# A change to a kernel

A Trainium2 kernel in raw Bass. Each change is traced through the code before it is run; then its result is given, and at the end why.

## The inputs

From the reference program:

~~~python
kernel_name = 'mk_decoder_postln_d1_seqx_r8_835e7f'
~~~

The reference program's inputs, by name, type and shape:

~~~text
x: float32 [8, 256, 128]
ctx_1024: float32 [8, 256, 128]
mask_BxS2_bf1: bool [8, 256]
L0_attn_w_in: float32 [384, 128]
L0_attn_w_out: float32 [128, 128]
L0_attn_beta: float32 [16, 11]
L0_xattn_Wq: float32 [128, 128]
L0_xattn_bq: float32 [128]
L0_xattn_Wk: float32 [128, 128]
L0_xattn_bk: float32 [128]
L0_xattn_Wv: float32 [128, 128]
L0_xattn_bv: float32 [128]
L0_xattn_Wp: float32 [128, 128]
L0_xattn_bp: float32 [128]
L0_ffn_Wr: float32 [128, 8]
L0_ffn_W1: float32 [8, 128, 512]
L0_ffn_W3: float32 [8, 128, 512]
L0_ffn_W2: float32 [8, 512, 128]
~~~

## The kernel

This version passes the check below. Parts that the changes do not touch are left out, as marked.

~~~python
from contextlib import ExitStack
import numpy as np
import concourse.bass as bass
from concourse import mybir
ALU = mybir.AluOpType
ACT = mybir.ActivationFunctionType
AX = mybir.AxisListType
F32 = mybir.dt.float32
BF16 = mybir.dt.bfloat16
U32 = mybir.dt.uint32
U8 = mybir.dt.uint8
P = 128
NB, S, D = 8, 256, 128
T = NB * S
NT = S // P
H, DH = 16, 8
M = 11
SC = float(np.float32(DH ** -0.5))
E, K, F = 8, 2, 512
CAP = 640
CT = CAP // P
FT = F // P
HALF = CAP // 2
ROW = D + 2
NROWS = E * CAP
EPS = 1e-5
CLAMP = 10000.0
FAR = 1.0e6
NOWHERE = 1 << 20
# ... lines 30 to 35 stand in the diff
DC = 4
DT = T // P // DC
X_BUFS = 4
R2 = float(np.sqrt(2.0))
# ... lines 40 to 43 left out
MASK_ROW = PRODS * DH
# ... lines 45 to 49 left out
def constants():
# ... lines 51 to 53 left out
    inv = (1.0 / np.float32(10000.0) ** (np.arange(0, DH, 2, dtype=np.float32) / np.float32(DH))).astype(np.float32)
    fr = np.outer(np.arange(S, dtype=np.float32), inv).astype(np.float32)
    ang = np.concatenate([fr, fr], axis=1).T[p % DH]
# ... lines 57 to 66 left out
def build(nc, x_d, ctx_d, mrow_d, mcol_d, beta_d, wa_d, bias_d, brow_d, wr_d, w1_d, w3_d, w2_d, const_d, dest_d,
          rows_d, out_d):
    ctx = ExitStack()
    with ctx:
        def sb(name, shape, dt=F32):
            return ctx.enter_context(nc.sbuf_tensor(name, shape, dt))
        def sem(name):
            return ctx.enter_context(nc.semaphore(name))
# ... lines 75 to 77 left out
        xe_d = dram("xe_scratch", [NROWS, ROW])
        yb_d = dram("y_scratch", [K * T, D])
        banks = [ctx.enter_context(nc.psum_tensor(f"bank{i}", [P, 512], F32)) for i in range(2)]
        pairs = [ctx.enter_context(nc.psum_tensor(f"pair{i}", [P, 1024], F32)) for i in range(3)]
        BK = [banks[0][:, :], banks[1][:, :]] + [pairs[i // 2][:, 512 * (i % 2):512 * (i % 2) + 512] for i in range(6)]
# ... lines 83 to 87 left out
        betas = sb("betas", [P, M])
# ... lines 89 to 107 left out
        feat = [sb(f"feat{i}", [P, M, 2, S]) for i in range(2)]
# ... lines 109 to 113 left out
        wbd = [sb(f"wbd{i}", [P, M, P]) for i in range(2)]
        oT = sb("oT", [P, S])
# ... lines 116 to 128 left out
        mx = [sb(f"mx{i}", [P, NT, H]) for i in range(2)]
# ... lines 130 to 132 left out
        pr = [sq[:, :, :].rearrange("p a (g s) -> p (a g) s", g=2), sb("pr1", [P, 4, S])]
        vp = [sb(f"vp{i}", [P, NT, H, 32]) for i in range(2)]
        ot = sb("ot", [P, 16, 32])
        on = sb("on", [P, 16, 32])
        rden = sb("rden", [P, 16, 2])
        odn = sb("odn", [P, 512])
# ... lines 139 to 146 left out
        lg = sb("lg", [P, NT, E])
        v8 = sb("v8", [P, NT, 8])
        i8 = sb("i8", [P, NT, 8], U32)
        idf = sb("idf", [P, NT, K])
        oh = sb("oh", [P, NT, K, E])
        ohs = sb("ohs", [P, NT, E], BF16)
        cnt = [sb(f"cnt{i}", [P, E], BF16) for i in range(2)]
        ohsum = sb("ohsum", [P, E], BF16)
        dv = sb("dv", [P, NT])
        ev = sb("ev", [P, NT])
        ev1 = sb("ev1", [P, NT])
        pm = sb("pm", [P, NT * K, E])
        pos = sb("pos", [P, NT * K])
        over = sb("over", [P, NT * K])
        slf = sb("slf", [P, NT * K])
        slot = [sb(f"slot{i}", [P, NT * K], U32) for i in range(2)]
        xp = [sb(f"xp{i}", [P, NT, K, ROW]) for i in range(2)]
# ... lines 164 to 167 left out
        xe = [carve(feat[i], 0, CT * ROW) for i in range(2)] + [half_words(qb[2])[:, 0:CT * ROW]]
        xe = [t.rearrange("p (c r) -> p c r", c=CT) for t in xe]
        xeT = [carve(feat[i], 700, CAP) for i in range(2)]
        hid = [carve(feat[i], 1400, FT * CAP).rearrange("p (f c) -> p f c", f=FT) for i in range(2)]
        ye = [carve(feat[i], 4000, CT * D).rearrange("p (c d) -> p c d", c=CT) for i in range(2)]
        sil = [carve(feat[i], 4700, HALF) for i in range(2)]
        w1 = [wbd[i][:, 0:4, :].rearrange("p m n -> p (m n)") for i in range(2)] + [half_words(kb[2])[:, 0:F]]
        w3 = [wbd[i][:, 4:8, :].rearrange("p m n -> p (m n)") for i in range(2)] + [half_words(kb[2])[:, F:2 * F]]
        w2 = [carve(feat[i], 5100, F) for i in range(2)] + [half_words(kb[2])[:, 2 * F:3 * F]]
        w2 = [t.rearrange("p (f d) -> p f d", f=FT) for t in w2]
        def spare(tile, at):
            return half_words(tile)[:, at * DT * D:(at + 1) * DT * D].rearrange("p (t d) -> p t d", d=D)
        yl = [[spare(qb[k], c) for k in range(K)] for c in range(DC)]
# ... lines 181 to 185 left out
        rstdd = sb("rstdd", [P, 16])
        PRE = {NB: 2, NB + 1: 2}
        PRE_N = sum(PRE.values())
        assert PRE_N % 2 == 0 and PRE_N <= NSLOT
# ... lines 190 to 195 stand in the diff
            return 0 if n + E_LAG >= NSLOT * NB and n % 2 else 2
        def before(pair, n):
            return max([j + 1 for j in range(n) if pair(j) == pair(n)], default=0)
        names = {}
        def s_(name):
            if name not in names:
                names[name] = sem(name)
            return names[name]
        par = lambda b: b % 2
        def fl(b, m):
            return feat[par(b)][:, m].rearrange("p a s -> p (a s)")
# ... lines 207 to 210 left out
        def _(sp):
# ... lines 212 to 230 left out
            def pack(b):
                qd, kd = qb[b % QK_BUFS], kb[b % QK_BUFS]
                if b == 0:
                    sp.wait_ge(s_("qk_rows"), 32 * QK_BUFS)
                    sp.wait_ge(s_("maskb_set"), 1)
                if b >= QK_BUFS:
                    sp.wait_ge(s_("e_mm"), NSLOT * (b - QK_BUFS + 1))
                sp.wait_ge(s_(f"parts_out{par(b)}"), PUTS * (b // 2 + 1))
                for w, dst in enumerate((qd, kd)):
                    src = packed_d[b, w].rearrange("(h d) r s -> h (d r) s", d=DH).rearrange("h p s -> p h s")
                    sp.dma_start(dst[0:MASK_ROW, :, :], src).then_inc(s_(f"packed{b % QK_BUFS}"), 16)
                sp.dma_start(qd[MAX_ROW:MAX_ROW + 3, :, :].rearrange("p h s -> p (h s)"), rows_d[3:6, :]) \
                    .then_inc(s_(f"packed{b % QK_BUFS}"), 16)
                sp.dma_start(kd[MASK_ROW:MASK_ROW + 1, :, :], maskb[b:b + 1, None, :].to_broadcast([1, H, S])) \
                    .then_inc(s_(f"packed{b % QK_BUFS}"), 16)
# ... lines 246 to 264 left out
            sp.wait_ge(s_("qk_cleared"), 2 * QK_BUFS)
# ... lines 266 to 270 left out
            def put_max(b):
                sp.wait_ge(s_("mT_ev"), b + 1)
                sp.wait_ge(s_("m_mm"), NSLOT * (b + 1))
                for r in range(3):
                    sp.dma_start(qb[b % QK_BUFS][MAX_ROW + r:MAX_ROW + r + 1, :, :], mT[par(b)][H * r:H * r + H, :]) \
                        .then_inc(s_(f"max_put{b % QK_BUFS}"), 16)
# ... lines 277 to 291 left out
            def load_w(e):
                if e == 2:
                    sp.wait_ge(s_("e_mm"), NSLOT * NB)
# ... lines 295 to 307 left out
            sp.wait_ge(s_("rows_out0"), 8 * NB * NT * K)
            sp.wait_ge(s_("rows_out1"), 8 * NB * NT * K)
# ... lines 310 to 326 left out
            sp.wait_ge(s_("xe_cleared"), 16 * (NROWS // (4 * P)))
            sp.wait_ge(s_("y_cleared"), 16 * (K * T // (4 * P)))
        @block.tensor
        def _(pe):
            b_T, b_Q, b_KV, b_V2, b_ST, b_O, b_R1, b_R2 = BK
            def mm(out, lhsT, rhs, start=True, stop=True):
                return pe.matmul(out, lhsT, rhs, start=start, stop=stop)
# ... lines 334 to 355 left out
            def x1_transpose(i):
                if 0 <= i + 1 - LAG < NB:
                    b = i + 1 - LAG
                    pe.wait_ge(s_("x1_done"), NT * (b + 1))
                    pe.wait_ge(s_("y_clip"), 2 * min(NB, b + LAG + 2))
# ... lines 361 to 376 stand in the diff
                    pe.wait_ge(s_("kvt_ev"), b)
                for t in range(NT):
                    for g in range(4):
                        ins = mm(b_ST[32 * g:32 * g + 32, 0:32 * M].rearrange("p (j v) -> p j v", j=M),
                                 val[par(b)][:, t, 32 * g:32 * g + 32],
                                 feat[par(b)][:, :, 1, t * P + 32 * g:t * P + 32 * g + 32], t == 0, t == NT - 1)
                ins.then_inc(s_("kv_mm"), 1)
            def project(b):
# ... lines 385 to 392 left out
                mm(b_Q[:, 0:S], wa[:, W_Q:W_Q + D], xT[:, :])
                for t in range(NT):
                    ins = mm(b_KV[:, t * 256:(t + 1) * 256], xT[:, t * P:(t + 1) * P], wa[:, W_KV:W_KV + 2 * D])
                ins.then_inc(s_("qkv_mm"), 1)
            def rope_project(b):
# ... lines 398 to 412 left out
                mm(b_R2[:, 0:S], wa[:, W_XQR:W_XQR + D], x1T[:, :]).then_inc(s_("rope_mm"), 1)
            def out_project(b):
                pe.wait_ge(s_("oT_ev"), b + 1)
# ... lines 416 to 419 left out
                for t in range(NT):
                    ins = mm(b_V2[:, t * P:(t + 1) * P], oT[:, t * P:(t + 1) * P], wa[:, W_O:W_O + D])
                ins.then_inc(s_("y_mm"), 1)
            def m_slot(n):
                b, k = divmod(n, NSLOT)
                c, hq = divmod(k, 4)
                if n == 0:
                    pe.wait_ge(s_("oT_ev"), NB)
# ... lines 428 to 432 left out
                if k == 0:
                    pe.wait_ge(s_(f"packed{b % QK_BUFS}"), 16 * 4 * (b // QK_BUFS + 1))
                if before(m_pair, n):
                    pe.wait_ge(s_("max_done"), before(m_pair, n))
                for g in range(4):
                    h = 4 * hq + g
                    ins = mm(pairs[m_pair(n)][:, g * S:(g + 1) * S], qb[b % QK_BUFS][:, h, c * P:(c + 1) * P],
                             kb[b % QK_BUFS][:, h, :])
# ... lines 441 to 451 stand in the diff
                x1_transpose(i)
                if 0 <= i < NB:
                    out_project(i)
                for n in pre_slots(i):
                    m_slot(n)
            od, gb = BK[0], BK[1]
            def max_transpose(b):
                pe.wait_ge(s_("nm_done"), b + 1)
                g_free(("mt", b))
                for c in range(NT):
                    ins = pe.transpose(gb[0:3 * H, :].bitcast(BF16)[:, c * P:(c + 1) * P],
                                       nm[:, c, :, :].rearrange("p r h -> p (r h)"), idb[:, :])
                ins.then_inc(s_("mT_mm"), 1)
            def e_slot(n):
                b, k = divmod(n, NSLOT)
                hq, kc = divmod(k, 2)
                if k == 0:
                    pe.wait_ge(s_(f"max_put{b % QK_BUFS}"), 48 * (b // QK_BUFS + 1))
                if before(e_pair, n):
                    pe.wait_ge(s_("exp_done"), before(e_pair, n))
                if e_pair(n) != 2:
                    pe.wait_ge(s_("max_done"), NSLOT * NB)
# ... lines 474 to 478 left out
            def pv_slot(n):
# ... lines 480 to 482 left out
                pe.wait_ge(s_("exp_done"), n + 1)
                if k == 0:
                    pe.wait_ge(s_("vp_set"), 2 * (b + 1))
                    if b >= 1:
                        pe.wait_ge(s_("od_read"), b)
# ... lines 488 to 490 left out
                ins.then_inc(s_("pv_mm"), 1)
# ... lines 492 to 499 left out
            def wp(b):
                pe.wait_ge(s_("odn_done"), b + 1)
                g_free(("wp", b))
                for t in range(NT):
                    for tt in range(2):
                        ins = mm(gb[:, t * P:(t + 1) * P], odn[:, tt * S + t * P:tt * S + (t + 1) * P],
                                 wa[:, W_XP + tt * D:W_XP + (tt + 1) * D], tt == 0, tt == 1)
                ins.then_inc(s_("wp_mm"), 1)
            def x2_transpose(b):
                pe.wait_ge(s_("x2_done"), NT * (b + 1))
                g_free(("x2t", b))
                for t in range(NT):
                    ins = pe.transpose(gb[:, t * P:(t + 1) * P], x2[:, b, t, :], ident)
                ins.then_inc(s_("x2T_mm"), 1)
            def logits(b):
                pe.wait_ge(s_("x2T_ev"), b + 1)
                g_free(("log", b))
                for t in range(NT):
                    ins = mm(gb[:, t * E:(t + 1) * E], x2T[:, t * P:(t + 1) * P], wr[:, :])
                ins.then_inc(s_("lg_mm"), 1)
            def positions(b):
                pe.wait_ge(s_("ohs_done"), b + 1)
                if b == 0:
                    pe.wait_ge(s_("cnt_done"), 1)
                else:
                    pe.wait_ge(s_("cnt_next"), b)
                g_free(("pos", b))
                for t in range(NT):
                    mm(gb[:, t * E:(t + 1) * E], trib[:, :], ohs[:, t, :], True, False)
                    if t == 1:
# ... lines 530 to 553 stand in the diff
                    pe.wait_ge(s_("pm_done"), NB)
                else:
                    pe.wait_ge(s_("xeT_ev"), 2 * e)
# ... lines 557 to 560 left out
            def hidden(n):
                e, k = divmod(n, 2 * FT)
                f, half = divmod(k, 2)
# ... lines 564 to 568 left out
                gu = pairs[n % 2]
                r = xeT[par(e)][:, half * HALF:(half + 1) * HALF]
                mm(gu[:, 0:HALF], w1[e % E_BUFS][:, f * P:(f + 1) * P], r)
                mm(gu[:, 512:512 + HALF], w3[e % E_BUFS][:, f * P:(f + 1) * P], r).then_inc(s_("gu_mm"), 1)
            def down(e, c):
# ... lines 574 to 578 left out
                for f in range(FT):
                    ins = mm(BK[6 + n % 2][:, 0:P], hid[par(e)][:, f, c * P:(c + 1) * P], w2[e % E_BUFS][:, f, :],
# ... lines 581 to 591 left out
                down(E - 1, c)
        @block.scalar
        def _(act):
# ... lines 595 to 605 stand in the diff
                    act.activation(sq[:, 0, :], fl(f, 1), ACT.Square, scale=0.5).then_inc(s_("sq2"), 1)
                    act.copy(val[par(f)][:, :, :],
                             b_KV.rearrange("p (t k n) -> p t k n", t=NT, k=2)[:, :, 1, :]).then_inc(s_("val_ev"), 1)
# ... lines 609 to 611 left out
                    act.activation(fl(f, 2), sq[:, 0, :], ACT.Identity, bias=minus1[:, :]).then_inc(s_("t2"), 1)
                if 0 <= f < NB:
                    act.wait_ge(s_("t2"), f + 1)
                    act.activation(sq[:, 1, :], fl(f, 2), ACT.Square, scale=R2).then_inc(s_("sq4"), 1)
# ... lines 616 to 621 stand in the diff
                    b = i + 1
                    act.wait_ge(s_("w_done"), b + 1)
                    for g in range(4):
                        act.copy(wbd[par(b)][32 * g:32 * g + 32, :, 32 * g:32 * g + 32], wq_[32 * g:32 * g + 32, :, :]) \
                            .then_inc(s_("wbd_set"), 1)
                if 0 <= i + 3 < NB:
# ... lines 628 to 633 left out
                    act.copy(xT[:, :], b_T[:, 0:S]).then_inc(s_("xT_ev"), 1)
                if 0 <= r + 1 < NB:
# ... lines 636 to 638 left out
                    act.copy(cT[:, :], b_T[:, S:2 * S]).then_inc(s_("cT_ev"), 1)
                    act.wait_ge(s_("x1T_mm"), r + 2)
                    act.copy(x1T[:, :], b_Q[:, 0:S]).then_inc(s_("x1T_ev"), 1)
                if 0 <= r < NB:
                    act.wait_ge(s_("rope_sum"), r + 1)
                    if r >= 2:
                        act.wait_ge(s_(f"parts_out{par(r)}"), PUTS * (r // 2))
                    act.copy(parts[par(r)][:, 0], rsum[:, :, :]).then_inc(s_("rope_hi"), 1)
# ... lines 647 to 659 stand in the diff
                m = n - E_LAG
                if 0 <= m < NSLOT * NB:
# ... lines 662 to 681 stand in the diff
                def take_xeT(e):
                    act.wait_ge(s_("xeT_mm"), 2 * e + 1)
                    act.copy(xeT[par(e)][:, 0:4 * P], BK[0][:, :]).then_inc(s_("xeT_ev"), 1)
                    act.wait_ge(s_("xeT_mm"), 2 * e + 2)
                    act.copy(xeT[par(e)][:, 4 * P:CAP], BK[1][:, 0:P]).then_inc(s_("xeT_ev"), 1)
                if e == 0:
                    take_xeT(0)
                for f in range(FT):
                    for half in range(2):
# ... lines 691 to 694 left out
                        act.activation(sil[n % 2], pairs[n % 2][:, 0:HALF], ACT.Silu).then_inc(s_("silu_done"), 1)
                        if e + 1 < E and 2 * f + half == CT + 1:
                            take_xeT(e + 1)
            for c in range(DC):
                act.wait_ge(s_("shift_done"), c + 1)
                for t in range(DT):
                    i = DT * c + t
                    act.activation(fin[c][:, t, :], fin[c][:, t, :], ACT.Identity, bias=shift[:, i:i + 1],
                                   scale=rstdd[:, i:i + 1]).then_inc(s_("fin_done"), 1)
        @block.vector
        def _(dve):
            b_T, b_Q, b_KV, b_V2, b_ST, b_O, b_R1, b_R2 = BK
            tt, ts, stt = dve.tensor_tensor, dve.tensor_scalar, dve.scalar_tensor_tensor
            chain = [0]
            def link(ins):
                chain[0] += 1
                ins.then_inc(s_("dve_chain"), 1)
                dve.wait_ge(s_("dve_chain"), chain[0])
            def keep(ins):
                chain[0] += 1
                ins.then_inc(s_("dve_chain"), 1)
                return chain[0]
            def need(at):
                dve.wait_ge(s_("dve_chain"), at)
            for i in range(2):
                dve.memset(feat[i][:, 0, :, :], 1.0)
                dve.memset(wbd[i][:, :, :], 0.0)
            link(dve.memset(on[:, :, :], 0.0))
            dve.memset(on[:, 0:8, BIAS_COL:BIAS_COL + 1], 1.0)
# ... lines 724 to 727 left out
            link(dve.tensor_copy(trib[:, :], cn[:, C_TRI:C_TRI + P]))
            need(chain[0])
            dve.wait_ge(s_("small_in"), 16 * 7)
            dve.wait_ge(s_("wa_in"), 16)
            sgn = cn[:, C_SGN:C_SGN + P]
            tt(wa[:, W_XQR:W_XQR + D], wa[:, W_XQR:W_XQR + D], sgn, ALU.mult).then_inc(s_("rot_signs"), 1)
            tt(wa[:, W_XKR:W_XKR + D], wa[:, W_XKR:W_XKR + D], sgn, ALU.mult).then_inc(s_("rot_signs"), 1)
# ... lines 735 to 741 stand in the diff
            link(ins)
            link(ts(tmask[:, :], mcol8[:, :], 1.0, None, ALU.mult))
            ts(maskb[:, :], mrow8[:, :], -1.0, MASKED, ALU.add, ALU.mult).then_inc(s_("maskb_set"), 1)
            def clip(b):
                dve.wait_ge(s_("qkv_mm"), b + 1)
                y = feat[par(b)]
                ts(y[:, 1, 0, :], b_Q[:, 0:S], 1.0 / SC, -1.0 / SC, ALU.min, ALU.max).then_inc(s_("y_clip"), 1)
                ts(y[:, 1, 1, :].rearrange("p (t n) -> p t n", t=NT),
                   b_KV.rearrange("p (t k n) -> p t k n", t=NT, k=2)[:, :, 0, :],
                   1.0 / SC, -1.0 / SC, ALU.min, ALU.max).then_inc(s_("y_clip"), 1)
            def features(b):
                dve.wait_ge(s_("y_clip"), 2 * (b + 1))
# ... lines 754 to 762 stand in the diff
                dve.wait_ge(s_("kv_mm"), b + 1)
                dve.transpose(kvt[:, :, :].rearrange("p j v -> p (j v)"), b_ST[:, 0:32 * M]).then_inc(s_("kvt_ev"), 1)
                dve.wait_ge(s_("kvt_ev"), b + 1)
# ... lines 766 to 772 stand in the diff
                need(a7)
                keep(tt(k(5), k(5), k(3), ALU.subtract))
                a7 = keep(stt(k(7), k(1), -SC, k(7), ALU.mult, ALU.add))
                need(a6)
                a10 = keep(stt(k(10), k(10), 2.0, k(6), ALU.mult, ALU.subtract))
                need(a7)
                keep(tt(k(9), k(9), k(7), ALU.subtract))
                need(a10)
                link(stt(k(10), k(2), -2.0, k(10), ALU.mult, ALU.add))
                if b >= 1:
# ... lines 783 to 796 stand in the diff
                need(by)
                keep(stt(w(1), y, -SC, w(1), ALU.mult, ALU.add))
                keep(tt(w(0), w(0), w(8), ALU.subtract))
                need(chain[0])
                dve.tensor_copy(tmp32[:, 0, 0:1], w(0)[:, 0:1]).then_inc(s_("w_done"), 1)
            def values(b):
                dve.wait_ge(s_("v2_mm"), b + 1)
                tt(v2[:, b].rearrange("p t n -> p (t n)").rearrange("p (t n) -> p t n", t=NT),
                   b_V2[:, 0:S].rearrange("p (t n) -> p t n", t=NT),
                   brow[:, None, 0:D].to_broadcast([P, NT, D]), ALU.add).then_inc(s_("v2_ev"), 1)
            def rope(b):
# ... lines 808 to 810 left out
                for w in range(2):
                    for bank, table, off, dst in ((b_R1, C_COS, 0, rc), (b_R2, C_SIN, 2, rs)):
                        stt(dst[:, w, :], bank[:, w * S:(w + 1) * S], bias[:, off + w:off + w + 1],
                            cn[:, table:table + S], ALU.add, ALU.mult).then_inc(s_("rope_mul"), 1)
            def norm_stats(src, st, mvt, done):
                for t in range(NT):
                    at = keep(dve.bn_stats(st[:, t, :], src[:, t, :]))
                need(at)
                for t in range(NT):
                    dve.bn_aggr(mvt[:, t, :], st[:, t, :]).then_inc(s_(done), 1)
            def norm1(b):
                dve.wait_ge(s_("y_mm"), b + 1)
# ... lines 823 to 831 left out
            def row_max(n):
                b, k = divmod(n, NSLOT)
                c, hq = divmod(k, 4)
                dve.wait_ge(s_("m_mm"), n + 1)
                dve.tensor_reduce(mx[par(b)][:, c, 4 * hq:4 * hq + 4],
                                  pairs[m_pair(n)][:, :].rearrange("p (g s) -> p g s", g=4), AX.X, ALU.max) \
                    .then_inc(s_("max_done"), 1)
            for i in A_STEPS:
# ... lines 840 to 851 left out
                if 0 <= i < NB:
                    norm1_end(i)
                for n in pre_slots(i):
# ... lines 855 to 879 stand in the diff
                    dve.wait_ge(s_("x2_done"), NT * b)
                for t in range(NT):
                    ins = stt(x2p[:, t, :], gb[:, t * P:(t + 1) * P], tmask[:, b * NT + t:b * NT + t + 1],
                              xres[:, b, t, :], ALU.mult, ALU.add)
# ... lines 884 to 905 stand in the diff
                        cn[:, C_IOTA:C_IOTA + 32].rearrange("p (a e) -> p a e", e=E),
                        idf[:, :, :].rearrange("p t k -> p (t k)")[:, :, None].to_broadcast([P, NT * K, E]),
# ... lines 908 to 947 stand in the diff
                dve.wait_ge(s_("silu_done"), n + 1)
                if r == 0 and e >= 2:
                    dve.wait_ge(s_("ye_mm"), CT * (e - 1))
                tt(hid[par(e)][:, f, half * HALF:(half + 1) * HALF], sil[n % 2], pairs[n % 2][:, 512:512 + HALF],
                   ALU.mult).then_inc(s_("hid_done"), 1)
            def take_y(e, c):
# ... lines 954 to 957 left out
                ts(ye[par(e)][:, c, :], BK[6 + n % 2][:, 0:P], xe[e % E_BUFS][:, c, D:D + 1], None, ALU.mult) \
# ... lines 959 to 966 left out
            def sum_stats(c):
                dve.wait_ge(s_(f"y_in{c}"), 16 * K)
                link(tt(fin[c][:, :, :], yl[c][0][:, :, :], yl[c][1][:, :, :], ALU.add))
                link(tt(fin[c][:, :, :], fin[c][:, :, :], x2[:, 2 * c:2 * c + 2].rearrange("p b t d -> p (b t) d"), ALU.add))
                for t in range(DT):
                    at = keep(dve.bn_stats(st6d[:, DT * c + t, :], fin[c][:, t, :]))
# ... lines 973 to 975 left out
            def shifts(c):
                dve.wait_ge(s_("rstd3"), c + 1)
                stt(shift[:, DT * c:DT * (c + 1)], mvd[:, DT * c:DT * (c + 1), 0], -1.0, rstdd[:, DT * c:DT * (c + 1)],
                    ALU.mult, ALU.mult).then_inc(s_("shift_done"), 1)
# ... lines 980 to 985 left out
        def _(pool):
            tt, ts = pool.tensor_tensor, pool.tensor_scalar
            def copy(out, src):
                return ts(out, src, 1.0, 0.0, ALU.mult, ALU.add)
# ... lines 990 to 995 left out
            for i in range(QK_BUFS):
# ... lines 997 to 1007 left out
            def rsqrt(b, count, dst_v, mvt, dst, sem_mv, name, at, n):
                pool.wait_ge(s_(sem_mv), count)
                ts(dst_v, mvt, EPS, None, ALU.add).then_inc(s_("var_eps"), 1)
                at[0] += 1
                pool.wait_ge(s_("var_eps"), at[0])
                tt(dst, dst_v, halfs[:, 0:n], ALU.pow).then_inc(s_(name), 1)
            at = [0]
            for i in A_STEPS:
# ... lines 1016 to 1022 stand in the diff
                    rsqrt(i, NT * (i + 1), ve[:, :], mv[:, :, 1], rstd[:, :], "mv1", "rstd1", at, NT)
                if 0 <= r < NB:
                    pool.wait_ge(s_("rope_mul"), 4 * (r + 1))
                    tt(rsum[:, :, :], rc[:, :, :], rs[:, :, :], ALU.add).then_inc(s_("rope_sum"), 1)
                    pool.wait_ge(s_("rope_hi"), r + 1)
                    tt(rr[:, :, :], rsum[:, :, :], parts[par(r)][:, 0], ALU.subtract).then_inc(s_("rope_r"), 1)
# ... lines 1029 to 1037 stand in the diff
                    if b >= 2:
                        pool.wait_ge(s_("pv_mm"), NSLOT * (b - 1))
                    src = v2[:, b].rearrange("p c (u j g d) -> p (c u) j g d", u=2, j=2, g=4)
# ... lines 1041 to 1078 stand in the diff
                    pool.wait_ge(s_("ye_ev"), CT * e + c + 1)
                    pool.indirect_dma_start(
                        out=yb_d, out_offset=bass.IndirectOffsetOnAxis(ap=xe[e % E_BUFS][:, c, D + 1:D + 2].bitcast(U32), axis=0),
                        in_=ye[par(e)][:, c, :], in_offset=None, bounds_check=K * T - 1, oob_is_err=False) \
                        .then_inc(s_(f"ye_out{par(e)}"), 16)
            for c in range(DC):
                i, j = DT * c, DT * (c + 1)
                rsqrt(c, DT * (c + 1), ved[:, i:j], mvd[:, i:j, 1], rstdd[:, i:j], "mv3", "rstd3", at, DT)
def kernel(**inputs):
# ... lines 1088 to 1092 left out
    swap = _np.arange(D).reshape(H, 2, DH // 2)[:, ::-1].reshape(-1)
# ... lines 1094 to 1096 left out
    wp_rows[:, :, 0:2 * DH] = wp_t.reshape(2, 2, 4, DH, D).transpose(0, 2, 1, 3, 4).reshape(2, 4, 2 * DH, D)
    wp_rows[0, 0, BIAS_COL] = a["L0_xattn_bp"]
    w_in_t = a["L0_attn_w_in"].T
    wa = _np.concatenate([w_in_t, a["L0_attn_w_out"].T, wq.T, wq[swap].T, wk.T, wk[swap].T,
                          a["L0_xattn_Wv"].T, wp_rows[0].reshape(P, D), wp_rows[1].reshape(P, D)], axis=1)
# ... lines 1102 to 1121 left out
~~~

## The check

Each version is built for the chip and then run in the instruction-level simulator with its race detector on. The run must end, and the outputs must be finite and agree with the reference within bounds. A version can fail by a data race, a semaphore race, a deadlock, NaN or inf, wrong values, a read of memory that it has not written, or a refusal by the build. The simulator fills memory that was never written with NaN and refuses most reads of bytes that still belong to an earlier tile.

## Change 1, to the kernel above

~~~diff
--- before.py
+++ after.py
@@ -30,6 +30,13 @@
 MASKED = 1.0e30
 BIAS_COL = 2 * DH
 E_LAG = 12
+AT_SPLIT, AT_MT = 8, 9
+AT_OUT = E_LAG + 9
+AT_NORMAL, AT_BACK, AT_WP = AT_OUT + 1, AT_OUT + 2, AT_OUT + 4
+AT_NORM2 = AT_WP + 1
+AT_X2, AT_X2T, AT_LOGITS, AT_CLIP = AT_NORM2 + 2, AT_NORM2 + 3, AT_NORM2 + 4, AT_NORM2 + 5
+AT_CHOOSE = AT_CLIP + 4
+AT_PLACE = AT_CHOOSE + 1
 NSLOT = 8
 QK_BUFS = 3
 E_BUFS = 3
@@ -190,6 +197,10 @@
         def pre_slots(i):
             first = sum(v for k, v in PRE.items() if k < i)
             return range(first, first + PRE.get(i, 0))
+        SLOTS = range(NSLOT * (NB - 1) + AT_PLACE + 1)
+        def batch_at(n, offset):
+            b, k = divmod(n - offset, NSLOT)
+            return b if k == 0 and 0 <= b < NB else None
         def m_pair(n):
             return 1 if n < PRE_N else n % 2
         def e_pair(n):
@@ -361,16 +372,18 @@
                     for t in range(NT):
                         ins = pe.transpose(b_Q[:, t * P:(t + 1) * P], xres[:, b, t, :], ident)
                     ins.then_inc(s_("x1T_mm"), 1)
-            def out_features(b):
-                pe.wait_ge(s_("wbd_set"), 4 * (b + 1))
-                if b >= 1:
-                    pe.wait_ge(s_("oT_ev"), b)
-                for m in range(M):
-                    ins = mm(b_O[:, 0:S], wbd[par(b)][:, m, :], feat[par(b)][:, m, 0, :], m == 0, m == M - 1)
-                ins.then_inc(s_("out_mm"), 1)
+            def out_features(b, ms):
+                if ms[0] == 1:
+                    pe.wait_ge(s_("wbd_set"), 4 * (b + 1))
+                    if b >= 1:
+                        pe.wait_ge(s_("oT_ev"), b)
+                for m in ms:
+                    ins = mm(b_O[:, 0:S], wbd[par(b)][:, m, :], feat[par(b)][:, m, 0, :], m == 1, m == 0)
+                if ms[-1] == 0:
+                    ins.then_inc(s_("out_mm"), 1)
             def key_value(b):
-                pe.wait_ge(s_("f_dve"), 4 * (b + 1))
-                pe.wait_ge(s_("f_pool"), 2 * (b + 1))
+                pe.wait_ge(s_("f_dve"), 3 * (b + 1))
+                pe.wait_ge(s_("f_pool"), 3 * (b + 1))
                 pe.wait_ge(s_("f8"), b + 1)
                 pe.wait_ge(s_("val_ev"), b + 1)
                 if b >= 1:
@@ -441,11 +454,13 @@
                 ins.then_inc(s_("m_mm"), 1)
             for i in A_STEPS:
                 if 0 <= i < NB:
-                    out_features(i)
+                    out_features(i, [1, 2, 3, 4])
                 if 0 <= i + 2 < NB:
                     project(i + 2)
                 if 0 <= i + 1 < NB:
                     key_value(i + 1)
+                if 0 <= i < NB:
+                    out_features(i, [5, 6, 7, 8, 9, 10, 0])
                 if 0 <= i - LAG < NB:
                     rope_project(i - LAG)
                 transposes(i)
@@ -530,24 +545,23 @@
                         mm(gb[:, t * E:(t + 1) * E], onesb[:, :], ohs[:, 0, :], False, False)
                     ins = mm(gb[:, t * E:(t + 1) * E], onesb[:, :], cnt[par(b)][:, :], False, True)
                 ins.then_inc(s_("pos_mm"), 1)
-            for n in range(NSLOT * (NB + 3)):
-                b, k = divmod(n, NSLOT)
+            for n in SLOTS:
                 if PRE_N <= n < NSLOT * NB:
                     m_slot(n)
-                if k == 1 and 0 <= b - 1 < NB:
-                    max_transpose(b - 1)
+                if (b := batch_at(n, AT_MT)) is not None:
+                    max_transpose(b)
                 if 0 <= n - E_LAG < NSLOT * NB:
                     e_slot(n - E_LAG)
                 if 0 <= n - E_LAG - 1 < NSLOT * NB:
                     pv_slot(n - E_LAG - 1)
-                if k == 6 and 0 <= b - 2 < NB:
-                    wp(b - 2)
-                if k == 2 and 0 <= b - 3 < NB:
-                    x2_transpose(b - 3)
-                if k == 3 and 0 <= b - 3 < NB:
-                    logits(b - 3)
-                if k == 5 and 0 <= b - 3 < NB:
-                    positions(b - 3)
+                if (b := batch_at(n, AT_WP)) is not None:
+                    wp(b)
+                if (b := batch_at(n, AT_X2T)) is not None:
+                    x2_transpose(b)
+                if (b := batch_at(n, AT_LOGITS)) is not None:
+                    logits(b)
+                if (b := batch_at(n, AT_CHOOSE)) is not None:
+                    positions(b)
             def xe_transpose(e):
                 pe.wait_ge(s_(f"xe_in{e % E_BUFS}"), 16 * (e // E_BUFS + 1))
                 if e == 0:
@@ -595,11 +609,6 @@
             b_T, b_Q, b_KV, b_V2, b_ST, b_O, b_R1, b_R2 = BK
             for i in A_STEPS:
                 f, r = i + 2, i - LAG
-                if 0 <= i < NB:
-                    act.wait_ge(s_("out_mm"), i + 1)
-                    if i >= 1:
-                        act.wait_ge(s_("y_mm"), i)
-                    act.copy(oT[:, :], b_O[:, 0:S]).then_inc(s_("oT_ev"), 1)
                 if 0 <= f < NB:
                     act.wait_ge(s_("qkv_mm"), f + 1)
                     act.wait_ge(s_("y_clip"), 2 * (f + 1))
@@ -616,6 +625,12 @@
                 if 0 <= f < NB:
                     act.wait_ge(s_("sq4"), f + 1)
                     act.activation(fl(f, 4), sq[:, 1, :], ACT.Identity, bias=minus1[:, :]).then_inc(s_("t4"), 1)
+                if 0 <= i < NB:
+                    act.wait_ge(s_("out_mm"), i + 1)
+                    if i >= 1:
+                        act.wait_ge(s_("y_mm"), i)
+                    act.copy(oT[:, :], b_O[:, 0:S]).then_inc(s_("oT_ev"), 1)
+                if 0 <= f < NB:
                     act.wait_ge(s_("t4"), f + 1)
                     act.activation(fl(f, 8), fl(f, 4), ACT.Square, scale=R2).then_inc(s_("f8"), 1)
                 if 0 <= i + 1 < NB:
@@ -647,13 +662,9 @@
                     act.wait_ge(s_("rope_r"), r + 1)
                     act.copy(parts[par(r)][:, 1], rr[:, :, :]).then_inc(s_("rope_mid"), 1)
             gb = BK[1]
-            for n in range(NSLOT * (NB + 3)):
-                b, k = divmod(n, NSLOT)
-                if k == 1 and 0 <= b - 1 < NB:
-                    c = b - 1
+            for n in SLOTS:
+                if (c := batch_at(n, AT_MT)) is not None:
                     act.wait_ge(s_("mT_mm"), c + 1)
-                    if c >= QK_BUFS:
-                        act.wait_ge(s_(f"max_put{c % QK_BUFS}"), 48 * (c // QK_BUFS))
                     if c >= 2:
                         act.wait_ge(s_(f"max_put{(c - 2) % QK_BUFS}"), 48 * ((c - 2) // QK_BUFS + 1))
                     act.copy(mT[par(c)][:, :], gb[0:3 * H, :].bitcast(BF16)[:, 0:S]).then_inc(s_("mT_ev"), 1)
@@ -662,20 +673,17 @@
                     act.wait_ge(s_("e_mm"), m + 1)
                     if m >= 2:
                         act.wait_ge(s_("pv_mm"), m - 1)
-                    act.activation(pr[m % 2][:, :, :].rearrange("p g s -> p (g s)"), pairs[e_pair(m)][:, :], ACT.Exp, scale=SC) \
-                        .then_inc(s_("exp_done"), 1)
-                if k == 1 and 0 <= b - 3 < NB:
-                    c = b - 3
+                    act.activation(pr[m % 2][:, :, :].rearrange("p g s -> p (g s)"), pairs[e_pair(m)][:, :], ACT.Exp,
+                                   scale=SC).then_inc(s_("exp_done"), 1)
+                if (c := batch_at(n, AT_X2)) is not None:
                     act.wait_ge(s_("shift2_done"), c + 1)
                     for t in range(NT):
                         act.activation(x2[:, c, t, :], x2p[:, t, :], ACT.Identity, bias=shift2[:, t:t + 1],
                                        scale=rstdb[:, t:t + 1]).then_inc(s_("x2_done"), 1)
-                if k == 2 and 0 <= b - 3 < NB:
-                    c = b - 3
+                if (c := batch_at(n, AT_X2T)) is not None:
                     act.wait_ge(s_("x2T_mm"), c + 1)
                     act.copy(x2T[:, :], gb[:, 0:S]).then_inc(s_("x2T_ev"), 1)
-                if k == 5 and 0 <= b - 3 < NB:
-                    c = b - 3
+                if (c := batch_at(n, AT_CHOOSE)) is not None:
                     act.wait_ge(s_("dv_done"), c + 1)
                     act.activation(ev[:, :], dv[:, :], ACT.Exp).then_inc(s_("ev_done"), 1)
             for e in range(E):
@@ -735,7 +743,7 @@
             sc = cn[:, C_SGNC:C_SGNC + 1]
             link(ts(bias[:, 2:4], bias[:, 2:4], sc, None, ALU.mult))
             link(ts(betas[:, 1:2], betas[:, 1:2], SC * SC, None, ALU.mult))
-            link(ts(betas[:, 6:7], betas[:, 6:7], 2.0, None, ALU.mult))
+            link(ts(betas[:, 6:8], betas[:, 6:8], 2.0, None, ALU.mult))
             link(ts(betas[:, 10:11], betas[:, 10:11], 2.0, None, ALU.mult))
             for m in range(M):
                 ins = ts(bm[:, m, :], cn[:, C_BLK:C_BLK + 32], betas[:, m:m + 1], None, ALU.mult)
@@ -754,9 +762,9 @@
                 dve.wait_ge(s_("t2"), b + 1)
                 stt(fl(b, 3), fl(b, 1), 2 * SC, fl(b, 2), ALU.mult, ALU.mult).then_inc(s_("f_dve"), 1)
                 dve.wait_ge(s_("t4"), b + 1)
+                if b >= 2:
+                    dve.wait_ge(s_("out_mm"), b - 1)
                 stt(fl(b, 5), fl(b, 1), 2 * SC, fl(b, 4), ALU.mult, ALU.mult).then_inc(s_("f_dve"), 1)
-                dve.wait_ge(s_("f_dve"), 4 * b + 1)
-                stt(fl(b, 7), fl(b, 3), 2.0, fl(b, 4), ALU.mult, ALU.mult).then_inc(s_("f_dve"), 1)
                 dve.wait_ge(s_("f8"), b + 1)
                 stt(fl(b, 9), fl(b, 1), 2 * SC, fl(b, 8), ALU.mult, ALU.mult).then_inc(s_("f_dve"), 1)
             def combine(b):
@@ -766,7 +774,7 @@
                 k = lambda j: kvt[:, j, :]
                 w = lambda j: wq_[:, j, :]
                 a3 = keep(stt(k(3), k(1), -SC, k(3), ALU.mult, ALU.add))
-                a7 = keep(tt(k(7), k(7), k(5), ALU.subtract))
+                a7 = keep(stt(k(7), k(7), 2.0, k(5), ALU.mult, ALU.subtract))
                 keep(tt(k(8), k(8), k(0), ALU.subtract))
                 a6 = keep(stt(k(6), k(6), 2.0, k(2), ALU.mult, ALU.subtract))
                 a9 = keep(stt(k(9), k(1), -2.0 * SC, k(9), ALU.mult, ALU.add))
@@ -783,14 +791,14 @@
                     dve.wait_ge(s_("wbd_set"), 4 * b)
                 link(tt(wq_[:, :, :], kvt[:, :, :], bm[:, :, :], ALU.mult))
                 v, y, x = tmp32[:, 0, :], tmp32[:, 1, :], tmp32[:, 2, :]
-                keep(tt(v, w(7), w(9), ALU.add))
+                keep(stt(v, w(7), 0.5, w(9), ALU.mult, ALU.add))
                 b3 = keep(tt(w(3), w(3), w(5), ALU.subtract))
-                b7 = keep(tt(w(7), w(7), w(9), ALU.subtract))
+                b7 = keep(stt(w(7), w(9), -2.0, w(7), ALU.mult, ALU.add))
                 bx = keep(tt(x, w(6), w(10), ALU.add))
                 need(b3)
                 by = keep(tt(y, w(3), v, ALU.add))
                 need(b7)
-                keep(tt(w(5), w(5), w(7), ALU.subtract))
+                keep(stt(w(5), w(7), -0.5, w(5), ALU.mult, ALU.add))
                 need(bx)
                 keep(stt(w(2), x, -0.5, w(2), ALU.mult, ALU.add))
                 keep(tt(w(6), w(6), w(10), ALU.subtract))
@@ -855,25 +863,14 @@
                     row_max(n)
             od, gb = BK[0], BK[1]
             def split_max(b):
+                m = mx[par(b)][:, :, :]
                 dve.wait_ge(s_("max_done"), NSLOT * (b + 1))
                 if b >= 1:
                     dve.wait_ge(s_("mT_mm"), b)
-                m = mx[par(b)][:, :, :]
                 link(ts(nm[:, :, 0, :], m, -1.0, None, ALU.mult))
                 link(stt(mr[:, :, :], m, -1.0, nm[:, :, 0, :], ALU.mult, ALU.subtract))
                 link(dve.tensor_copy(nm[:, :, 1, :], mr[:, :, :]))
                 tt(nm[:, :, 2, :], mr[:, :, :], nm[:, :, 1, :], ALU.subtract).then_inc(s_("nm_done"), 1)
-            def normalise(b):
-                dve.wait_ge(s_("pv_mm"), NSLOT * (b + 1))
-                dve.transpose(ot[:, :, :].rearrange("p a c -> p (a c)"), od).then_inc(s_("od_read"), 1)
-                dve.wait_ge(s_("od_read"), b + 1)
-                link(dve.reciprocal(rden[:, :, :], ot[:, :, 16:18]))
-                link(tt(on[:, :, 0:16].rearrange("p a (j d) -> p a j d", j=2),
-                        ot[:, :, 0:16].rearrange("p a (j d) -> p a j d", j=2),
-                        rden[:, :, :, None].to_broadcast([P, 16, 2, DH]), ALU.mult))
-                if b >= 1:
-                    dve.wait_ge(s_("wp_mm"), b)
-                dve.transpose(odn[:, :], on[:, :, :].rearrange("p a c -> p (a c)")).then_inc(s_("odn_done"), 1)
             def norm2(b):
                 dve.wait_ge(s_("wp_mm"), b + 1)
                 if b >= 1:
@@ -884,22 +881,37 @@
                 ins.then_inc(s_("x2_sum"), 1)
                 dve.wait_ge(s_("x2_sum"), b + 1)
                 norm_stats(x2p, st6b, mvb, "mv2")
+            def take_outputs(b):
+                dve.wait_ge(s_("pv_mm"), NSLOT * (b + 1))
+                dve.transpose(ot[:, :, :].rearrange("p a c -> p (a c)"), od).then_inc(s_("od_read"), 1)
+            def normalise(b):
+                dve.wait_ge(s_("od_read"), b + 1)
+                link(dve.reciprocal(rden[:, :, :], ot[:, :, 16:18]))
+                tt(on[:, :, 0:16].rearrange("p a (j d) -> p a j d", j=2),
+                   ot[:, :, 0:16].rearrange("p a (j d) -> p a j d", j=2),
+                   rden[:, :, :, None].to_broadcast([P, 16, 2, DH]), ALU.mult).then_inc(s_("on_done"), 1)
+            def features_down(b):
+                dve.wait_ge(s_("on_done"), b + 1)
+                if b >= 1:
+                    dve.wait_ge(s_("wp_mm"), b)
+                dve.transpose(odn[:, :], on[:, :, :].rearrange("p a c -> p (a c)")).then_inc(s_("odn_done"), 1)
             def norm2_shift(b):
                 dve.wait_ge(s_("rstd2"), b + 1)
                 stt(shift2[:, :], mvb[:, :, 0], -1.0, rstdb[:, :], ALU.mult, ALU.mult).then_inc(s_("shift2_done"), 1)
-            def route(b):
+            def clip_logits(b):
                 dve.wait_ge(s_("lg_mm"), b + 1)
                 ts(lg[:, :, :], gb[:, 0:NT * E].rearrange("p (t e) -> p t e", t=NT), CLAMP, -CLAMP, ALU.min, ALU.max) \
                     .then_inc(s_("lg_done"), 1)
+            def choose(b):
                 dve.wait_ge(s_("lg_done"), b + 1)
                 for t in range(NT):
                     at = keep(dve.max(v8[:, t, :], lg[:, t, :]))
                 need(at)
+                for t in range(NT):
+                    at = keep(dve.max_index(i8[:, t, :], v8[:, t, :], lg[:, t, :]))
                 if b >= 1:
                     dve.wait_ge(s_("w_all"), b)
                 tt(dv[:, :], v8[:, :, 1], v8[:, :, 0], ALU.subtract).then_inc(s_("dv_done"), 1)
-                for t in range(NT):
-                    at = keep(dve.max_index(i8[:, t, :], v8[:, t, :], lg[:, t, :]))
                 need(at)
                 link(dve.tensor_copy(idf[:, :, :], i8[:, :, 0:K]))
                 link(tt(oh[:, :, :, :].rearrange("p t k e -> p (t k) e"),
@@ -908,40 +920,54 @@
                         ALU.is_equal))
                 if b >= 1:
                     dve.wait_ge(s_("pos_mm"), b)
+                    dve.wait_ge(s_("ohsum"), b)
                 tt(ohs[:, :, :], oh[:, :, 0, :], oh[:, :, 1, :], ALU.add).then_inc(s_("ohs_done"), 1)
-            def place(b):
+            def take_positions(b):
                 dve.wait_ge(s_("pos_mm"), b + 1)
                 tt(pm[:, :, :].rearrange("p (t k) e -> p t k e", t=NT),
                    gb[:, 0:NT * E].rearrange("p (t e) -> p t e", t=NT)[:, :, None, :].to_broadcast([P, NT, K, E]),
                    oh[:, :, :, :], ALU.mult).then_inc(s_("pm_done"), 1)
+            def place(b):
+                w = xp[par(b)]
+                dve.wait_ge(s_("ev_done"), b + 1)
+                total = keep(ts(ev1[:, :], ev[:, :], 1.0, 1e-12, ALU.add, ALU.add))
                 dve.wait_ge(s_("pm_done"), b + 1)
-                link(dve.tensor_reduce(pos[:, :], pm[:, :, :], AX.X, ALU.add))
-                keep(ts(over[:, :], pos[:, :], float(CAP), FAR, ALU.is_ge, ALU.mult))
-                link(stt(slf[:, :], idf[:, :, :].rearrange("p t k -> p (t k)"), float(CAP), pos[:, :],
-                         ALU.mult, ALU.add))
+                rank = keep(dve.tensor_reduce(pos[:, :], pm[:, :, :], AX.X, ALU.add))
                 if b >= 2:
                     dve.wait_ge(s_(f"rows_out{par(b)}"), 16 * NT * K * (b // 2))
+                need(total)
+                first = keep(dve.reciprocal(w[:, :, 0, D], ev1[:, :]))
+                need(rank)
+                keep(ts(over[:, :], pos[:, :], float(CAP), FAR, ALU.is_ge, ALU.mult))
+                row = keep(stt(slf[:, :], idf[:, :, :].rearrange("p t k -> p (t k)"), float(CAP), pos[:, :],
+                               ALU.mult, ALU.add))
+                need(first)
+                tt(w[:, :, 1, D], ev[:, :], w[:, :, 0, D], ALU.mult).then_inc(s_("w_all"), 1)
+                need(row)
                 tt(slot[par(b)][:, :], slf[:, :], over[:, :], ALU.add).then_inc(s_("slot_done"), 1)
-                dve.wait_ge(s_("ev_done"), b + 1)
-                link(ts(ev1[:, :], ev[:, :], 1.0, 1e-12, ALU.add, ALU.add))
-                link(dve.reciprocal(xp[par(b)][:, :, 0, D], ev1[:, :]))
-                tt(xp[par(b)][:, :, 1, D], ev[:, :], xp[par(b)][:, :, 0, D], ALU.mult).then_inc(s_("w_all"), 1)
-            for n in range(NSLOT * (NB + 3)):
-                b, k = divmod(n, NSLOT)
-                if k == 0 and 0 <= b - 1 < NB:
-                    split_max(b - 1)
-                if k == 1 and 0 <= b - 3 < NB:
-                    norm2_shift(b - 3)
+            for n in SLOTS:
+                if (b := batch_at(n, AT_OUT)) is not None:
+                    take_outputs(b)
+                if (b := batch_at(n, AT_X2)) is not None:
+                    norm2_shift(b)
+                if (b := batch_at(n, AT_CLIP)) is not None:
+                    clip_logits(b)
+                if (b := batch_at(n, AT_PLACE)) is not None:
+                    take_positions(b)
                 if PRE_N <= n < NSLOT * NB:
                     row_max(n)
-                if k == 5 and 0 <= b - 2 < NB:
-                    normalise(b - 2)
-                if k == 7 and 0 <= b - 2 < NB:
-                    norm2(b - 2)
-                if k == 4 and 0 <= b - 3 < NB:
-                    route(b - 3)
-                if k == 6 and 0 <= b - 3 < NB:
-                    place(b - 3)
+                if (b := batch_at(n, AT_SPLIT)) is not None:
+                    split_max(b)
+                if (b := batch_at(n, AT_NORMAL)) is not None:
+                    normalise(b)
+                if (b := batch_at(n, AT_BACK)) is not None:
+                    features_down(b)
+                if (b := batch_at(n, AT_NORM2)) is not None:
+                    norm2(b)
+                if (b := batch_at(n, AT_CHOOSE)) is not None:
+                    choose(b)
+                if (b := batch_at(n, AT_PLACE)) is not None:
+                    place(b)
             def hid_mul(n):
                 e, r = divmod(n, 2 * FT)
                 f, half = divmod(r, 2)
@@ -1016,7 +1042,11 @@
                 f, r = i + 2, i - LAG
                 if 0 <= f < NB:
                     pool.wait_ge(s_("t4"), f + 1)
+                    if f >= 2:
+                        pool.wait_ge(s_("out_mm"), f - 1)
                     tt(fl(f, 6), fl(f, 2), fl(f, 4), ALU.mult).then_inc(s_("f_pool"), 1)
+                    pool.wait_ge(s_("f_dve"), 3 * f + 1)
+                    tt(fl(f, 7), fl(f, 3), fl(f, 4), ALU.mult).then_inc(s_("f_pool"), 1)
                     pool.wait_ge(s_("f8"), f + 1)
                     tt(fl(f, 10), fl(f, 2), fl(f, 8), ALU.mult).then_inc(s_("f_pool"), 1)
                 if 0 <= i < NB:
@@ -1029,9 +1059,8 @@
                     pool.wait_ge(s_("rope_mid"), r + 1)
                     tt(parts[par(r)][:, 2], rr[:, :, :], parts[par(r)][:, 1], ALU.subtract).then_inc(s_("rope_lo"), 1)
             pool.wait_ge(s_("xe_cleared"), 16 * (NROWS // (4 * P)))
-            for n in range(NSLOT * (NB + 3)):
-                b, k = divmod(n, NSLOT)
-                if k == 0 and 0 <= b < NB:
+            for n in SLOTS:
+                if (b := batch_at(n, 0)) is not None:
                     pool.wait_ge(s_("v2_ev"), b + 1)
                     if b == 0:
                         pool.wait_ge(s_("vp_const"), 6)
@@ -1041,38 +1070,37 @@
                     dst = vp[par(b)][:, :, :, :].rearrange("p c (u j g) n -> p (c u) j g n", u=2, j=2)
                     for j in range(2):
                         copy(dst[:, :, j, :, DH * j:DH * j + DH], src[:, :, j]).then_inc(s_("vp_set"), 1)
-                if k == 7 and 0 <= b - 2 < NB:
-                    c = b - 2
+                if (c := batch_at(n, AT_NORM2)) is not None:
                     rsqrt(c, NT * (c + 1), veb[:, :], mvb[:, :, 1], rstdb[:, :], "mv2", "rstd2", at, NT)
-                if k == 7 and 0 <= b - 3 < NB:
-                    c = b - 3
-                    pool.wait_ge(s_("slot_done"), c + 1)
-                    pool.wait_ge(s_("w_all"), c + 1)
-                    pool.wait_ge(s_("xp_set"), 3 * (c + 1))
-                    for t in range(NT):
-                        for k_ in range(K):
-                            pool.indirect_dma_start(
-                                out=xe_d, out_offset=bass.IndirectOffsetOnAxis(ap=slot[par(c)][:, t * K + k_:t * K + k_ + 1], axis=0),
-                                in_=xp[par(c)][:, t, k_, :], in_offset=None, bounds_check=NROWS - 1, oob_is_err=False) \
-                                .then_inc(s_(f"rows_out{par(c)}"), 16)
-                if k == 1 and 0 <= b - 3 < NB:
-                    c = b - 3
+                if (c := batch_at(n, AT_X2)) is not None:
                     pool.wait_ge(s_("x2_done"), NT * (c + 1))
                     if c >= 2:
                         pool.wait_ge(s_(f"rows_out{par(c)}"), 16 * NT * K * (c // 2))
                     for k_ in range(K):
                         copy(xp[par(c)][:, :, k_, 0:D], x2[:, c]).then_inc(s_("xp_set"), 1)
                     pool.tensor_copy(xp[par(c)][:, :, :, D + 1].bitcast(U32), dest[:, c]).then_inc(s_("xp_set"), 1)
-                if k == 4 and 0 <= b - 3 < NB:
-                    c = b - 3
+                if (c := batch_at(n, AT_CHOOSE)) is not None:
                     pool.wait_ge(s_("ohs_done"), c + 1)
                     if c == 0:
                         pool.wait_ge(s_("cnt_done"), 1)
+                    else:
+                        pool.wait_ge(s_("cnt_next"), c)
                     tt(ohsum[:, :], ohs[:, 0, :], ohs[:, 1, :], ALU.add).then_inc(s_("ohsum"), 1)
                     pool.wait_ge(s_("ohsum"), c + 1)
                     if c >= 1:
                         pool.wait_ge(s_("pos_mm"), c)
                     tt(cnt[par(c + 1)][:, :], cnt[par(c)][:, :], ohsum[:, :], ALU.add).then_inc(s_("cnt_next"), 1)
+                if (c := batch_at(n, AT_PLACE)) is not None:
+                    pool.wait_ge(s_("slot_done"), c + 1)
+                    pool.wait_ge(s_("w_all"), c + 1)
+                    pool.wait_ge(s_("xp_set"), 3 * (c + 1))
+                    for t in range(NT):
+                        for k_ in range(K):
+                            i = t * K + k_
+                            pool.indirect_dma_start(
+                                out=xe_d, out_offset=bass.IndirectOffsetOnAxis(ap=slot[par(c)][:, i:i + 1], axis=0),
+                                in_=xp[par(c)][:, t, k_, :], in_offset=None, bounds_check=NROWS - 1, oob_is_err=False) \
+                                .then_inc(s_(f"rows_out{par(c)}"), 16)
             pool.wait_ge(s_("y_cleared"), 16 * (K * T // (4 * P)))
             for e in range(E):
                 for c in range(CT):
~~~

### Trace

1. Hunks in order.
 - Constants: AT_OUT=21, AT_NORMAL=22, AT_BACK=23, AT_WP=25, AT_NORM2=26, AT_X2=28, AT_X2T=29, AT_LOGITS=30, AT_CLIP=31, AT_CHOOSE=35, AT_PLACE=36.
 - `SLOTS` = range(93), plus `batch_at`.
 - PE phase A: `out_features` is split in two around `project` and `key_value`; counts of `f_dve` and `f_pool` become 3 and 3.
 - PE phase B: `wp`, `x2_transpose`, `logits`, `positions` move on bank 1 (`gb`).
 - ACT: the `oT` copy moves after t4; one `max_put` wait goes; tasks move.
 - DVE: betas 7 doubled; feature 7 leaves; `out_mm` wait before feature 5; k7/w7 algebra changes; `normalise` and `route` are split; `place` is reordered.
 - Pool: computes feature 7, gets an `out_mm` wait, a `cnt_next` wait, and moved tasks.

2. Split accumulation in b_O. The order is m=1,2,3,4, then 5..10,0; start is `m == 1`, stop is `m == 0`. Between the halves PE writes b_Q, b_KV and b_ST, which are banks 1, 2 and 4; b_O is bank 5. No other start flag falls in bank 5, so the has_written bits survive, as the Trainium skill's PSUM page describes them per bank and quadrant. The first half waits `oT_ev` ≥ b. The group stays sound.

3. Does anything overwrite feat[par(i)] while the second half of batch i still reads it? Batch f=i+2 uses the same buffer. Features 1, 2, 3 and 4 are written behind `qkv_mm` ≥ i+3, and `project(i+2)` follows the first half, which read m=1..4. Feature 5 waits `out_mm` ≥ b-1 = i+1, and 9 follows it on DVE. Pool's 6 waits `out_mm` ≥ f-1, and 7 and 10 follow. Feature 8 is written by ACT after `act.wait_ge(s_("out_mm"), i + 1)` in the moved block. For f=2, i=0 the value is 1; for f=7, i=5 it is 6. Feature 0 is never rewritten. Each later reader half is covered.

4. Feature 7 on Pool reads fl3 after `f_dve` ≥ 3f+1. DVE increments three times a batch with fl3 first, so f=0 gives 1 and f=7 gives 22, both right. `key_value` needs 3(b+1) of each, matching 3,5,9 and 6,7,10. Overwriting fl3 two batches later follows `key_value`, which waited for Pool. Pool's operands are all SBUF, which is legal.

5. Does phase A now cycle? PE at i: first half, `project(i+2)`, `key_value(i+1)`, second half. `key_value(i+1)` needs features(i+1), which need `out_mm` ≥ i, given by PE at i-1. ACT at i reaches oT(i) after t4(i+2), needing `qkv_mm` and `y_clip` of i+2; `project(i+2)` precedes the second half. Could DVE put norm1(i) before clip(i+2)? The DVE loop order is left out. PE, however, already waits `y_clip` ≥ 2*min(NB, b+LAG+2) in `x1_transpose(i)` before `out_project(i)`, which with b=i+1-LAG means clip(i+2); such an order would have hung before. No cycle shows.

6. Algebra. New f7 is half the old. The key side becomes 2*k7 - k5, the same value. The w7 coefficient must double: `betas[:, 6:8]` does it. v = 0.5*w7 + w9 equals old; w7 = w7 - 2*w9 is twice the old difference; w5 = w5 - 0.5*w7 matches. v is issued before w7 is overwritten, and `need(b3)` covers v for y. Values hold.

7. Bank 1 order per eight slots: 8q+1 mt(q-1), wp(q-3); 8q+3 pos(q-4); 8q+5 x2t(q-3); 8q+6 log(q-3). `g_free`'s body is left out; it takes the user's name and batch, and whether it follows issue order cannot be seen. Readers assuming it waits for the previous user: mt→`mT_ev` at ACT 8q+1; wp→`x2_sum` at DVE 8q+2; pos→`pm_done` at 8q+4; x2t→`x2T_ev` at 8q+5; log→`lg_done` at 8q+7. Every reader comes before the next user's slot, except mt→wp in the same slot, where ACT copies mT ahead of its exp and needs only `mT_mm`. No stall.

8. Pool at slot 8b waits `pv_mm` ≥ 8(b-1), given by PE slot 8b+4. Can PE get there without later Pool work? PE 8b+3 positions(b-4) needs `cnt_next` ≥ b-4, from Pool slot 8b-5, done. It needs `ohs_done` from DVE choose(b-4) at 8b+3, which wants `ohsum` ≥ b-4 (same Pool slot) and `w_all` ≥ b-4 (DVE 8b-4). DVE 8b+4 blocks in `norm2_shift(b-3)` on `rstd2` from Pool 8b+2, yet PE slot 8b+4 wants `max_done` only through row_max(8b+2), already issued, and exp of ACT 8b+3. PE passes, Pool resumes, DVE resumes.

9. Attention tail. take_outputs(0) at 21 needs `pv_mm` ≥ 8, last from PE slot 20; pv_slot(8) at PE slot 21 waits `od_read` ≥ 1. ot is rewritten only after `on_done`, waited in `features_down`. odn is rewritten after `wp_mm` ≥ b. For b=7, wp is slot 81, norm2 82. `on` is rewritten at 8b+22 after norm2(b-1) at 8b+18 saw `wp_mm`, which followed the transpose.

10. Routing buffers. lg: clip(b) at 8b+31 follows choose(b-1) at 8b+27, whose `need(at)` covers max_index. v8 and dv: ACT's `ev_done` was waited by place(b-1) before choose(b). ev: dv(b) is held by `w_all` ≥ b, so ACT cannot overwrite early. ohs: PE readers by `pos_mm`, Pool reader by the new `ohsum` ≥ b. ohsum and cnt on Pool: the new `cnt_next` ≥ c orders the rewrite and the read. oh: take_positions(b-1) at 8b+28 and its `pm_done` wait precede choose(b) at 8b+35. idf: read by slf(b-1), closed by `need(row)`.

11. `place`: ev1→`need(total)`, pos→`need(rank)`, first→`need(first)`, slf and over→`need(row)`, as row is counted after over. xp and slot writes follow the `rows_out` wait for b-2. Pool's DMA waits `slot_done`, `w_all` and `xp_set`. Last place is 56+36=92, inside range(93).

12. Removed ACT wait on max_put for c-3: at batch c-1 the kept wait already covered (c-1)-2 = c-3 in full. It was redundant. split_max now follows row_max(8b+8), which writes the other mx buffer; the last is slot 64.

13. Phase C: bank 0 and 1 are free after `pm_done` ≥ 8, and positions(7) is the last gb user. Odd e slots from 53 use pair 0 and wait `max_done` ≥ 64, met by DVE slot 63.

14. Weighing: no fault followed from the printed lines. The riskiest new access is the second half of `out_features` reading features 5..10 after `project(i+2)` has released the writers; it is closed by `dve.wait_ge(s_("out_mm"), b - 1)`, its Pool twin and ACT's moved `out_mm` wait. The residual doubt is the unseen `g_free` under the new bank order, where a fixed order would give a race or hang. The forecast is a pass.

Verdict before the run: it passes the check (chance of passing: 84 in 100).

### Result

The version passed the check.

## Why change 1 passed

A near version failed with a data race:

~~~text
RaceCondition: Single-core race (core 0)
WRITE(ohs) without proper synchronization with prior op READ(ohs) which is Pool instruction #103, but this WRITE is only synchronized with Pool instructions through #102.
Prior Instruction I-4957 :  PL TensorTensor wait:S[cnt_done]>=1 out=[dt.bfloat16@ohsum_set:[[8, 128], [1, 8]]] in=[dt.bfloat16@ohs_set:[[16, 128], [1, 8]], dt.bfloat16@ohs_set+8:[[16, 128], [1, 8]]] op=AluOpType.add  update:S[ohsum]++1
[cut]
~~~

From that version to this one:

~~~diff
--- before.py
+++ after.py
@@ -921,4 +921,5 @@
                 if b >= 1:
                     dve.wait_ge(s_("pos_mm"), b)
+                    dve.wait_ge(s_("ohsum"), b)
                 tt(ohs[:, :, :], oh[:, :, 0, :], oh[:, :, 1, :], ALU.add).then_inc(s_("ohs_done"), 1)
             def take_positions(b):
@@ -1083,4 +1084,6 @@
                     if c == 0:
                         pool.wait_ge(s_("cnt_done"), 1)
+                    else:
+                        pool.wait_ge(s_("cnt_next"), c)
                     tt(ohsum[:, :], ohs[:, 0, :], ohs[:, 1, :], ALU.add).then_inc(s_("ohsum"), 1)
                     pool.wait_ge(s_("ohsum"), c + 1)
~~~

The easiest place to break was the reuse of `ohs`. `choose(b)` rewrites it while Pool reads `ohs` of batch b-1 into `ohsum`. `pos_mm` ≥ b does not cover that read: besides `ohs_done` and `g_free`, `positions(0)` waits only for `cnt_done`, and `positions(b-1)` waits for `cnt_next` ≥ b-1, which reaches Pool's batch b-2.

In the kernel before the change, `norm2_shift(b)` waited for `rstd2`, whose `rsqrt` stood in Pool slot 8b+23, after the `ohsum` add of b-1 in slot 8b+20. The new constants put `rsqrt(b)` at 8b+26 and that add at 8b+27, so this indirect cover is gone. `dve.wait_ge(s_("ohsum"), b)` replaces it directly.

The near version lacks that line. Its message names the write of `ohs` against Pool #103, I-4957, with `wait:S[cnt_done]>=1`. That is batch 0's add, so the write is likely batch 1's; #102, the last Pool instruction covered, is likely the end of `rsqrt(1)`. The rule is from code and message: a buffer that one engine rewrites after another engine reads it needs a wait that covers that read.

The `cnt_next` wait differs too, but it stands on Pool and the message does not name its accesses; its effect alone is not run.

On a chip. No chip run of this version is shown, and a pass in the simulator leaves that open.

The trace in hindsight. The forecast was right. Step 10 decided it: "Pool reader by the new `ohsum` ≥ b" is the line that the near version lacks, though the step did not show that `pos_mm` and `rstd2` fail to cover that read.

Step 3 is false in "Feature 0 is never rewritten": `xe` is `carve(feat[i], 0, CT * ROW)`, so the expert phase overlays it; no later batch's features do.

Step 7 is false in that ACT's `mT` copy "needs only `mT_mm`": for `c >= 2` it also waits for `max_put` of batch c-2, which step 12 itself calls the kept wait. That wait looks harmless, since `put_max(c-2)` needs `mT_ev` ≥ c-1, which ACT gives sixteen slots earlier.

Steps 5 and 7 rested on left-out lines, the DVE loop order and `g_free`; the pass settles both doubts for the simulator.

To carry over. When slots of a software pipeline move, check for each reused buffer that some wait still covers its last reader on every engine, since a wait meant for other data may have given that order only through the old slot positions.
